# A change to a kernel

A Trainium2 kernel in raw Bass. Each change is traced through the code before it is run; then its result is given, and at the end why.

## The inputs

From the reference program:

~~~python
kernel_name = 'mk_hybrid_d1_jaxref_r8_58bbe9'
~~~

The reference program's inputs, by name, type and shape:

~~~text
L0_attn_a_x: float32 [16, 256, 128]
L0_attn_a_wq: float32 [16, 64, 128]
L0_attn_a_wk: float32 [16, 64, 128]
L0_attn_a_wv: float32 [16, 64, 128]
L0_attn_a_wo: float32 [128, 1024]
L0_attn_b_Wq: float32 [128, 128]
L0_attn_b_Wk: float32 [128, 128]
L0_attn_b_Wv: float32 [128, 128]
L0_attn_b_Wo: float32 [128, 128]
L0_attn_b_bo: float32 [128]
L0_ffn_slot_init: float32 [64, 128]
L0_ffn_w1: float32 [256, 64]
L0_ffn_b1: float32 [64]
L0_ffn_w2: float32 [64, 64]
L0_ffn_b2: float32 [64]
L0_ffn_tau: float32 [1]
L0_ffn_Wih: float32 [384, 128]
L0_ffn_Whh: float32 [384, 128]
L0_ffn_bih: float32 [384]
L0_ffn_bhh: float32 [384]
L0_ffn_wq: float32 [128, 32]
L0_ffn_bq: float32 [32]
L0_ffn_wk: float32 [128, 32]
L0_ffn_bk: float32 [32]
L0_ffn_wv: float32 [128, 128]
L0_ffn_bv: float32 [128]
L0_ffn_ln_g: float32 [128]
L0_ffn_ln_b: float32 [128]
L0_ffn_wvp: float32 [128, 128]
L0_ffn_bvp: float32 [128]
L0_ffn_wo: float32 [128, 128]
L0_ffn_bo: float32 [128]
~~~

## The kernel

This version passes the check below. Parts that the changes do not touch are left out, as marked.

~~~python
import concourse.bass as bass
from concourse import mybir
from contextlib import ExitStack
import numpy as np
F32 = mybir.dt.float32
F16 = mybir.dt.float16
BF16 = mybir.dt.bfloat16
ACT = mybir.ActivationFunctionType
ALU = mybir.AluOpType
X_AXIS = mybir.AxisListType.X
NB, SEQ, D = 16, 256, 128
NT = NB * SEQ // 128
QT = SEQ // 128
H = 16
EA = 64
EB = D // H
GA = H // 4
NS, TOPK, DQ, DH = 64, 8, D // 4, D // 2
EPS = 1e-5
V_UP = 32.0
CHUNKS = 2
CB = NB // CHUNKS
CT = CB * QT
PAIRS = CB // 2
MASKED = -1e30
LARGEST = 3e38
TAKEN = -3e38
W = EA + 1
ROLLS = H // 2
HV = 10
TB = 8
class Chain:
    def __init__(self, eng, sem):
        self.eng, self.sem, self.count, self.looped = eng, sem, 0, 0
    def link(self, ins):
        self.count += 1
        ins.then_inc(self.sem, 1)
        self.eng.wait_ge(self.sem, self.looped + self.count)
    def enter(self, trip, per):
        self.looped, self.before, self.per = trip * per, self.count, per
    def leave(self, trips):
        assert self.count - self.before == self.per, (self.count - self.before, self.per)
        self.looped, self.count = 0, self.before + trips * self.per
def a_steps(first=False, last=False):
    steps = []
    for g in range(GA):
        prepare = not (last and g == GA - 1)
        def put(cond, *new):
            steps.extend((kind, g, n) for kind, n in new if cond)
        put(True, ("exps", 0))
        put(prepare, ("qk", 0))
        put(True, ("exps", 1))
        put(prepare, ("qk", 1))
        put(True, ("mask", 0), ("exps", 2), ("mask", 1))
        put(g == 1 and not first, ("project", 0))
        put(prepare, ("max", 0), ("v", 0))
        put(True, ("mask", 2))
        put(prepare, ("max", 1))
        put(True, ("pv", 0))
        put(prepare, ("max", 2))
        put(True, ("pv", 1))
        put(not (first and g == 0), ("turn", 0))
        put(g == 1 and not last, ("norm", 0))
        put(g == 2 and not last, ("apply", 0), ("xt", 0))
        put(prepare, ("maxrow", 0))
        put(True, ("normal", 0))
    return steps
def b_steps(par, former=True, before=True, ahead=True, ahead2=True):
    one, two = ahead, ahead2
    steps = []
    def put(cond, *names):
        if cond:
            steps.extend((n[0], par, n[1]) if isinstance(n, tuple) else (n, par, 0) for n in names)
    put(True, "soft")
    put(one, "v", ("roll", 0), ("roll", 1))
    put(before, "project")
    put(former, ("gather", 1))
    put(one, ("roll", 2))
    put(before, ("projects", 1))
    put(former, "normal")
    put(one, ("roll", 3))
    put(True, "sumexp")
    put(before, ("projects", 2))
    put(one, ("roll", 4))
    put(former, "expand")
    put(True, ("weigh", 0), ("weigh", 1))
    put(before, ("projects", 3))
    put(one, ("dots", 0), ("roll", 5))
    put(before, "add")
    put(two, "norm")
    put(True, ("weigh", 2))
    put(one, ("roll", 6), ("flip", 0))
    put(two, "apply")
    put(one, ("roll", 7))
    put(two, "xt")
    put(one, ("dots", 1))
    put(True, ("gather", 0))
    put(two, "qk")
    put(one, ("flip", 1))
    return steps
A_PROLOGUE = [("norm", 3, 0), ("apply", 3, 0), ("xt", 3, 0), ("qk", 3, 0), ("qk", 3, 1), ("v", 3, 0),
              ("max", 3, 0), ("max", 3, 1), ("max", 3, 2), ("maxrow", 3, 0)]
A_EPILOGUE = [("turn", 0, 0), ("project", 0, 0)]
B_PROLOGUE = [("norm", 0, 0), ("apply", 0, 0), ("xt", 0, 0), ("qk", 0, 0), ("v", 1, 0)]
for m in range(ROLLS):
    B_PROLOGUE += [("roll", 1, m)] + ([("dots", 1, m // 4)] if m % 4 == 3 else [])
B_PROLOGUE += [("flip", 1, 0), ("flip", 1, 1), ("norm", 1, 0), ("apply", 1, 0), ("xt", 1, 0), ("qk", 1, 0)]
B_EPILOGUE = []
for par in range(2):
    B_EPILOGUE += [("project", par, 0)] + [("projects", par, m) for m in range(1, 4)] + [("add", par, 0)]
    if par == 0:
        B_EPILOGUE += [("gather", par, 1), ("normal", par, 0), ("expand", par, 0)]
R_STEPS = ("qk", "v", "turn", "project", "xt", "maxrow")
def fills_of(steps):
    return [s for s in steps if s[0] in R_STEPS]
A_PLAN = [(A_PROLOGUE, -1, None), (a_steps(first=True), 0, None), (a_steps(), 1, NB - 2),
          (a_steps(last=True), NB - 1, None), (A_EPILOGUE, NB, None)]
B_PLAN = [(B_PROLOGUE, -1, None), (b_steps(0, former=False, before=False) + b_steps(1, before=False), 0, None),
          (b_steps(0) + b_steps(1), 1, NB // 2 - 2),
          (b_steps(0, ahead2=False) + b_steps(1, ahead=False, ahead2=False), NB // 2 - 1, None),
          (B_EPILOGUE, NB // 2, None)]
F_PLAN = [("stats", 0), ("stats", 1), ("apply", 0), ("hidden", 0), ("apply", 1), ("logits", 0), ("hidden", 1),
          ("logits", 1), ("top", 0), ("alpha", 0), ("read", 0), ("top", 1), ("slots", 0), ("inputs", 0), ("alpha", 1),
          ("read", 1), ("gates", 0), ("slots", 1), ("inputs", 1)]
LATER = ["gates", "candidate", "new", "qkv", "scores", "probs", "attend", "ynorm", "values", "out"]
for n in range(1, len(LATER) + 1):
    F_PLAN += [(LATER[m], c) for m, c in ((n, 0), (n - 1, 1)) if m < len(LATER)]
class Fill:
    def __init__(self, number, looped, former):
        self.bank, self.count, self.former = number % 2, number + 1 + looped, former
def run_plan(eng, plan, do, chain=None, per=0):
    number, history = 0, []
    for steps, index, trips in plan:
        mine = fills_of(steps)
        if trips:
            assert len(mine) % 2 == 0 and [f[0] for f in history[-2:]] == mine[-2:]
            with eng.Fori(0, trips) as i:
                if chain:
                    chain.enter(i, per)
                past, k = [(f, index - 1 + i) for f in mine[-2:]], 0
                for step in steps:
                    fill = None
                    if step[0] in R_STEPS:
                        fill = Fill(number + k, i * len(mine), past[-2])
                        past.append((step, index + i))
                        k += 1
                    do(step, index + i, fill)
            if chain:
                chain.leave(trips)
            history += [(f, index + trips - 1) for f in mine]
            number += trips * len(mine)
        else:
            for step in steps:
                fill = None
                if step[0] in R_STEPS:
                    fill = Fill(number, 0, history[-2] if len(history) >= 2 else None)
                    history.append((step, index))
                    number += 1
                do(step, index, fill)
PACK_NAMES = {
# ... lines 161 to 168 left out
def build(nc, x_in, w_in, shapes, out):
    ctx = ExitStack()
    with ctx:
        def sb(name, shape, dt=F32, stage=ctx):
            return stage.enter_context(nc.sbuf_tensor(name, shape, dt))
        def sem(name):
            return ctx.enter_context(nc.semaphore(name))
# ... lines 176 to 199 left out
        X = sb("X", [128, NT, D])
        stats, mv = sb("stats", [128, NT, 6]), sb("mv", [128, NT, 2])
        veps, rstd = sb("veps", [128, NT]), sb("rstd", [128, NT])
# ... lines 203 to 207 left out
        f_xs = [sb(f"f_xs{c}", [128, CT, D + 1]) for c in range(CHUNKS)]
        f_p = [sb(f"f_p{c}", [128, PAIRS, 2 * NS]) for c in range(CHUNKS)]
        with ExitStack() as in_f:
# ... lines 211 to 214 left out
            CHUNK_BUFFERS = {
# ... lines 216 to 243 left out
        PS = [ctx.enter_context(nc.psum_tensor(f"PS{i}", [128, 512], F32)) for i in range(8)]
        R, T, M, O = PS[0:2], PS[2:4], PS[4:6], PS[6:8]
# ... lines 246 to 251 left out
        def mm3(pe, dst, ah, al, bh, bl, start, stop):
            pe.matmul(dst, ah, bh, start=start, stop=False, skip_group_check=True)
            pe.matmul(dst, ah, bl, start=False, stop=False, skip_group_check=True)
            return pe.matmul(dst, al, bh, start=False, stop=stop, skip_group_check=True)
        def wait(eng, semaphore, value):
            if not (isinstance(value, int) and value <= 0):
                eng.wait_ge(semaphore, value)
        def one_tile(t):
            return slice(t, t + 1) if isinstance(t, int) else bass.ds(t, 1)
        def norm_stats(dve, link, X, tile, n, o=0):
            for t in range(n):
                ins = dve.bn_stats(stats[:, o + t, :], X[:, one_tile(tile + t), :].rearrange("p a d -> p (a d)"))
            link(ins)
            dve.memset(gate[:, :], 0.0)
            for t in range(n):
                ins = dve.bn_aggr(mv[:, o + t, :], stats[:, o + t, :])
            return ins
        def norm_rstd(pool, link, n, o=0):
            link(pool.tensor_tensor(veps[:, o:o + n], mv[:, o:o + n, 1], eps[:, 0:n], ALU.add))
            return pool.tensor_tensor(rstd[:, o:o + n], veps[:, o:o + n], minus_half[:, 0:n], ALU.pow)
        def norm_apply(dve, X, tile, n, dst, o=0):
            for t in range(n):
                ins = dve.tensor_scalar(dst[:, t, 0:D], X[:, one_tile(tile + t), :].rearrange("p a d -> p (a d)"),
                                        mv[:, o + t, 0:1], rstd[:, o + t:o + t + 1], ALU.subtract, ALU.mult)
            return ins
        a_filled = sem("a_filled")
        a_stats, a_rstd, a_normed = sem("a_stats"), sem("a_rstd"), sem("a_normed")
        a_xh, a_xl = sem("a_xh"), sem("a_xl")
        a_hi, a_lo, a_values, a_maxrow = sem("a_hi"), sem("a_lo"), sem("a_values"), sem("a_maxrow")
        a_max_mm, a_maxed = sem("a_max_mm"), sem("a_maxed")
        a_exp_mm, a_exped, a_masked = sem("a_exp_mm"), sem("a_exped"), sem("a_masked")
        a_pv, a_normal, a_turned, a_added = sem("a_pv"), sem("a_normal"), sem("a_turned"), sem("a_added")
        def a_read(step, b):
            kind, g, j = step
            u = GA * b + g
            return {"qk": (a_lo, 2 * (u + 1) + j + 1), "v": (a_values, u + 2), "maxrow": (a_maxrow, u + 2),
                    "turn": (a_turned, u), "project": (a_added, b), "xt": (a_xl, b + 2)}[kind]
        def bank3(g, j):
            return (3 * g + j) % 2
        a_even = sem("a_even")
        def evens(u, exps):
            return 2 * u + exps + 1
        def a_tensor(pe):
            def do(step, b, fill):
                kind, g, j = step
                u = GA * b + g
# ... lines 298 to 405 left out
        def a_scalar(act):
            def do(step, b, fill):
                kind, g, j = step
                u = GA * b + g
                me, nx = g % 2, (g + 1) % 2
                if kind in ("xt", "qk", "v", "turn"):
                    act.wait_ge(a_filled, fill.count)
                    src = R[fill.bank]
                if kind == "xt":
                    act.activation(xh[:, :], src[:, 0:SEQ], ACT.Copy).then_inc(a_xh, 1)
                elif kind == "qk":
                    act.activation(a_qk_h[:, nx, j, :, :].rearrange("p z t -> p (z t)"), src[:, :],
                                   ACT.Copy).then_inc(a_hi, 1)
                elif kind == "v":
                    act.activation(a_v[:, nx, :, :, 0:EA], src[:, :].rearrange("p (t h e) -> p t h e", t=QT, h=4),
                                   ACT.Copy, scale=1.0 / V_UP).then_inc(a_values, 1)
                elif kind == "exps":
                    act.wait_ge(a_exp_mm, 3 * u + j + 1)
                    act.activation(a_p[:, me, j, :], T[bank3(g, j)][:, :], ACT.Exp,
                                   scale=EA ** -0.5).then_inc(a_exped, 1)
                elif kind == "turn":
                    c = 2 * ((g - 1) % GA)
                    act.activation(a_ot[:, c:c + 2, :], src[:, :].rearrange("p (c t) -> p c t", c=2),
                                   ACT.Copy).then_inc(a_turned, 1)
            run_plan(act, A_PLAN, do)
        def a_vector(dve, chain):
            link = chain.link
            def do(step, b, fill):
                kind, g, j = step
                u = GA * b + g
                me, nx = g % 2, (g + 1) % 2
                if kind == "norm":
                    if isinstance(b, int) and b == 0:
                        dve.wait_ge(x_late, 16)
                    norm_stats(dve, link, X, (b + 1) * QT, QT).then_inc(a_stats, 1)
                elif kind == "apply":
                    dve.wait_ge(a_rstd, b + 2)
                    norm_apply(dve, X, (b + 1) * QT, QT, xn).then_inc(a_normed, 1)
                elif kind == "xt":
                    dve.wait_ge(a_xh, b + 2)
                    dve.tensor_tensor(xl[:, :], R[fill.bank][:, 0:SEQ], xh[:, :], ALU.subtract).then_inc(a_xl, 1)
                elif kind == "qk":
                    dve.wait_ge(a_hi, 2 * (u + 1) + j + 1)
                    dve.tensor_tensor(a_qk_l[:, nx, j, :, :].rearrange("p z t -> p (z t)"), R[fill.bank][:, :],
                                      a_qk_h[:, nx, j, :, :].rearrange("p z t -> p (z t)"),
                                      ALU.subtract).then_inc(a_lo, 1)
                elif kind == "max":
                    dve.wait_ge(a_max_mm, 3 * (u + 1) + j + 1)
                    dst = a_nm[:, nx, 0, :] if j == 0 else a_nm[:, nx, 1, j - 1:4:2]
                    dve.tensor_reduce(dst, M[bank3(g + 1, j)][:, :].rearrange("p (h k) -> p h k", h=4 if j == 0 else 2),
                                      X_AXIS, ALU.max, negate=True).then_inc(a_maxed, 1)
                elif kind == "maxrow":
                    dve.wait_ge(a_filled, fill.count)
                    dve.tensor_copy(a_nmt[:, nx, :], RB16[fill.bank][0:4, 0:SEQ]).then_inc(a_maxrow, 1)
                elif kind == "mask":
                    dve.wait_ge(a_exped, 3 * u + j + 1)
                    p = a_p[:, me, j, :].rearrange("p (h q) -> p h q", h=2 if j < 2 else 4)[:, :, 0:128]
                    dve.tensor_tensor(p, p, w["limit_k"][:, 0:2 if j < 2 else 4, :], ALU.min).then_inc(a_masked, 1)
                elif kind == "normal":
                    dve.wait_ge(a_pv, 2 * u + 2)
                    for q in range(QT):
                        o = O[q][:, 0:4 * W].rearrange("p (h e) -> p h e", h=4)
                        ins = dve.reciprocal(a_rs[:, q, :], o[:, :, EA:EA + 1].rearrange("p h a -> p (h a)"))
                    link(ins)
                    for q in range(QT):
                        o = O[q][:, 0:4 * W].rearrange("p (h e) -> p h e", h=4)
                        ins = dve.tensor_tensor(a_o[:, me, q, :, :], o[:, :, 0:EA],
                                                a_rs[:, q, :].unsqueeze(2).to_broadcast([128, 4, EA]), ALU.mult)
                    ins.then_inc(a_normal, 1)
                elif kind == "project":
                    dve.wait_ge(a_filled, fill.count)
                    xb = X[:, bass.ds((b - 1) * QT, QT), :]
                    dve.tensor_tensor(xb, R[fill.bank][:, 0:SEQ].rearrange("p (t d) -> p t d", t=QT), xb,
                                      ALU.add).then_inc(a_added, 1)
            run_plan(dve, A_PLAN, do, chain, 1 + GA)
            dve.wait_ge(a_added, NB)
        def a_gpsimd(pool, chain):
            def do(step, b, fill):
                if step[0] == "norm":
                    pool.wait_ge(a_stats, b + 2)
                    norm_rstd(pool, chain.link, QT).then_inc(a_rstd, 1)
            run_plan(pool, A_PLAN, do, chain, 1)
        b_filled = sem("b_filled")
        b_stats, b_rstd, b_normed = sem("b_stats"), sem("b_rstd"), sem("b_normed")
        b_xh, b_xl, b_hi, b_lo, b_values = sem("b_xh"), sem("b_xl"), sem("b_hi"), sem("b_lo"), sem("b_values")
        b_rolled, b_multiplied, b_dotted = sem("b_rolled"), sem("b_multiplied"), sem("b_dotted")
        b_shifted, b_exped, b_weighed, b_normal = sem("b_shifted"), sem("b_exped"), sem("b_weighed"), sem("b_normal")
        b_raised, b_flipped = sem("b_raised"), sem("b_flipped")
        b_gathered, b_expanded, b_added = sem("b_gathered"), sem("b_expanded"), sem("b_added")
        def rolled_values(par, t, h0, n):
            v = b_v[:, par, t, h0:h0 + 1, 0:1]
            return bass.AP(v.tensor, v.offset, [list(v.ap[0]), [EB, n], [1, EB], [EB, H]])
        def rolled_exps(par, t, h0, n):
            x = b_e[:, par, t, 0:1, h0:h0 + 1]
            return bass.AP(x.tensor, x.offset, [list(x.ap[0]), [1, n], [0, EB], [H, H]])
        def b_read(step, i):
            kind, par, j = step
            b = 2 * i + par
            return {"qk": (b_lo, b + 3), "v": (b_values, b + 2), "project": (b_added, b - 1), "xt": (b_xl, b + 3)}[kind]
        def b_tensor(pe):
            bank = [None]
            def do(step, i, fill):
                kind, par, j = step
                b = 2 * i + par
# ... lines 510 to 575 left out
        def b_scalar(act):
            def do(step, i, fill):
                kind, par, j = step
                b = 2 * i + par
                if kind in ("xt", "qk", "v"):
                    act.wait_ge(b_filled, fill.count)
                    src = R[fill.bank]
                if kind == "xt":
                    act.activation(xh[:, :], src[:, 0:SEQ], ACT.Copy).then_inc(b_xh, 1)
                elif kind == "qk":
                    act.activation(b_qt[:, par, :], src[:, 0:SEQ], ACT.Copy)
                    act.activation(b_kh[:, par, :], src[:, SEQ:2 * SEQ], ACT.Copy).then_inc(b_hi, 1)
                elif kind == "v":
                    wait(act, b_weighed, 3 * b)
                    for n in range(2):
                        ins = act.activation(b_v[:, 1 - par, :, n * H:(n + 1) * H, :].rearrange("p t h e -> p t (h e)"),
                                             src[:, 0:SEQ].rearrange("p (t c) -> p t c", t=QT), ACT.Copy)
                    ins.then_inc(b_values, 1)
                elif kind == "dots":
                    act.wait_ge(b_dotted, 2 * (b + 1) + j + 1)
                    act.activation(b_st[:, j, :], M[j][:, :], ACT.Copy).then_inc(b_raised, 1)
                elif kind == "soft":
                    act.wait_ge(b_shifted, b + 1)
                    act.activation(b_e[:, par, :, :, :], b_e[:, par, :, :, :], ACT.Exp, scale=EB ** -0.5).then_inc(b_exped, 1)
                elif kind == "expand":
                    act.wait_ge(b_normal, b)
                    wait(act, b_added, b - 2)
                    for r in range(TB):
                        for t in range(QT):
                            ins = act.activation(b_ox[:, 1 - par, t, :, :, r], b_o[:, t, :, :].rearrange("p h e -> p e h"),
                                                 ACT.Copy, scale=w["rowmask"][:, r:r + 1])
                    ins.then_inc(b_expanded, 1)
            run_plan(act, B_PLAN, do)
        def b_vector(dve, chain):
            link, bank = chain.link, [None]
            def do(step, i, fill):
                kind, par, j = step
                b = 2 * i + par
                if kind == "norm":
                    norm_stats(dve, link, X, (b + 2) * QT, QT).then_inc(b_stats, 1)
                elif kind == "apply":
                    dve.wait_ge(b_rstd, b + 3)
                    norm_apply(dve, X, (b + 2) * QT, QT, xn).then_inc(b_normed, 1)
                elif kind == "xt":
                    dve.wait_ge(b_xh, b + 3)
                    dve.tensor_tensor(xl[:, :], R[fill.bank][:, 0:SEQ], xh[:, :], ALU.subtract).then_inc(b_xl, 1)
                elif kind == "qk":
                    dve.wait_ge(b_hi, b + 3)
                    dve.tensor_tensor(b_kl[:, par, :], R[fill.bank][:, SEQ:2 * SEQ], b_kh[:, par, :],
                                      ALU.subtract).then_inc(b_lo, 1)
                elif kind == "roll":
                    dve.wait_ge(b_rolled, ROLLS * (b + 1) + j + 1)
                    if j % 4 == 0:
                        wait(dve, b_dotted, 2 * b + j // 4 + 1)
# ... lines 630 to 654 left out
                elif kind == "gather":
                    dve.wait_ge(b_weighed, 3 * b if j else 3 * b + 1)
                    ins = dve.tensor_reduce(b_s[:, par ^ j, j, :], b_w8[:, j, :, :, :].rearrange("p h e s -> p (h e) s"),
                                            X_AXIS, ALU.add)
# ... lines 659 to 670 left out
                elif kind == "add":
                    projected, count = bank[0]
                    dve.wait_ge(b_filled, count)
                    for t in range(QT):
                        for m in range(QT):
                            xb = X[64 * t:64 * t + 64, bass.ds((b - 2) * QT + m, 1), :].rearrange("p a d -> p (a d)")
                            ins = dve.tensor_tensor(xb, projected[64 * m:64 * m + 64, t * 128:(t + 1) * 128], xb,
                                                    ALU.add)
                    ins.then_inc(b_added, 1)
            run_plan(dve, B_PLAN, do, chain, 2 * 6)
            dve.wait_ge(b_added, NB)
        def b_gpsimd(pool, chain):
            def do(step, i, fill):
                kind, par, j = step
                b = 2 * i + par
                if kind == "norm":
                    pool.wait_ge(b_stats, b + 3)
                    norm_rstd(pool, chain.link, QT).then_inc(b_rstd, 1)
                elif kind == "weigh":
                    t, heads = ((0, range(HV, H)), (1, range(0, H // 2)), (1, range(H // 2, H)))[j]
                    if j == 0:
                        pool.wait_ge(b_exped, b + 1)
                        pool.wait_ge(b_values, b + 1)
                        wait(pool, b_gathered, b)
                    elif j == 1:
                        wait(pool, b_normal, b)
                    for h in heads:
                        ins = pool.tensor_tensor(b_w8[:, t, h, :, :],
                                                 b_v[:, par, t, h:h + H, :].rearrange("p s e -> p e s"),
                                                 b_e[:, par, t, :, h].unsqueeze(1).to_broadcast([128, EB, H]), ALU.mult)
                    ins.then_inc(b_weighed, 1)
            run_plan(pool, B_PLAN, do, chain, 2)
        f = {n: sem("f_" + n) for n in (
            "stats", "rstd", "normed", "xt_mm", "xt_ev", "h_mm", "gelu", "logit_mm", "shifted", "logit_exp",
            "alpha", "alt_mm", "alt_ev", "si_mm", "si", "sit_mm", "sit", "gi_mm", "gates", "gates_tanh", "n_in",
            "n_tanh", "new", "qkv_mm", "q", "kv", "score_mm", "score", "score_exp", "prob", "pt_mm", "pt", "y_mm",
            "y", "yt_mm", "yt", "so_mm", "so", "out_mm", "added", "ystats", "yrstd")}
        GROUPS = CT // 4
        def f_order(t):
            b, q = divmod(t, QT)
            return (b // 2) * 4 + q * 2 + b % 2
        def f_plan(do, rep):
            for kind, c in F_PLAN:
                do(kind, c, c + rep * CHUNKS + 1)
        def f_banks(c):
            return PS[4 * c:4 * c + 4], (PS[6:8], PS[4:6])[c]
        def f_tensor(pe, rep):
            def do(kind, c, k):
                v = chunk[c]
                B, L = f_banks(c)
                if kind == "hidden":
                    pe.wait_ge(f["normed"], k)
                    for n in range(GROUPS):
                        wait(pe, f["xt_ev"], (k - 1) * GROUPS + n - 1 if (c or n >= 2) else 0)
                        for t in range(4):
                            ins = pe.transpose(PS[n % 2][:, t * 128:(t + 1) * 128], v["xs"][:, 4 * n + t, 0:D], ident[:, :])
                        ins.then_inc(f["xt_mm"], 1)
                        if n >= 1:
                            router(pe, c, k, n - 1)
                    router(pe, c, k, GROUPS - 1)
                elif kind == "logits":
                    for t in range(CT):
                        if t % 4 == 0:
                            pe.wait_ge(f["gelu"], (k - 1) * GROUPS + t // 4 + 1)
                        o = f_order(t)
                        ins = pe.matmul(L[o // 8][:, (o % 8) * NS:(o % 8 + 1) * NS], f_h[:, t * 128:(t + 1) * 128],
                                        w2s[:, :], start=True, stop=True)
                    ins.then_inc(f["logit_mm"], 1)
                elif kind == "read":
                    pe.wait_ge(f["alpha"], k)
                    for p in range(PAIRS):
                        for par in range(2):
                            for q in range(QT):
                                ins = pe.matmul(B[p // 2][64 * par:64 * par + 64, (p % 2) * 129:(p % 2) * 129 + 129],
                                                v["al"][:, 4 * p + 2 * q + par, :], v["xs"][:, 4 * p + 2 * par + q, :],
                                                start=q == 0, stop=q == QT - 1)
                    ins.then_inc(f["si_mm"], 1)
                    for n in range(CT // 2):
                        ins = pe.transpose(B[2 + n // 4][:, (n % 4) * 128:(n % 4 + 1) * 128],
                                           v["al"][:, 2 * n:2 * n + 2, :].rearrange("p a s -> p (a s)"), ident[:, :])
                    ins.then_inc(f["alt_mm"], 1)
                elif kind == "inputs":
                    pe.wait_ge(f["si"], k)
                    for p in range(PAIRS):
                        ins = pe.transpose(B[0][:, p * 128:(p + 1) * 128], v["si"][:, p, :], ident[:, :])
                    ins.then_inc(f["sit_mm"], 1)
                    pe.wait_ge(f["sit"], k)
                    pe.wait_ge(f["alt_ev"], k)
                    for n in range(3):
                        ins = pe.matmul(B[1 + n][:, :], w["wih_t"][:, n * 128:(n + 1) * 128], v["sit"][:, :],
                                        start=True, stop=True)
                    ins.then_inc(f["gi_mm"], 1)
                elif kind == "qkv":
                    pe.wait_ge(f["new"], k)
                    pe.matmul(B[0][0:DQ, :], w["wq"][:, :], v["sn"][:, :], start=True, stop=True)
                    pe.matmul(B[1][0:DQ, :], w["wk"][:, :], v["sn"][:, :], start=True, stop=True)
                    for p in range(PAIRS):
                        pe.matmul(B[2][:, p * 128:(p + 1) * 128], v["sn"][:, p * 128:(p + 1) * 128], w["wv"][:, :],
                                  start=True, stop=False)
                        ins = pe.matmul(B[2][:, p * 128:(p + 1) * 128], ones[0:1, :], w["bv"][:, :],
                                        start=False, stop=True)
                    ins.then_inc(f["qkv_mm"], 1)
                elif kind == "scores":
                    pe.wait_ge(f["q"], k)
                    pe.wait_ge(f["kv"], k)
                    for p in range(PAIRS):
                        for par in range(2):
                            sl = slice(p * 128 + par * 64, p * 128 + par * 64 + 64)
                            ins = pe.matmul(B[3][64 * par:64 * par + 64, p * NS:(p + 1) * NS], v["q"][:, sl], v["k"][:, sl],
                                            start=True, stop=True)
                    ins.then_inc(f["score_mm"], 1)
                elif kind == "probs":
                    pe.wait_ge(f["prob"], k)
# ... lines 784 to 814 left out
            def router(pe, c, k, n):
                pe.wait_ge(f["xt_ev"], (k - 1) * GROUPS + n + 1)
                wait(pe, f["gelu"], (k - 1) * GROUPS + n - 1 if (c or n >= 2) else 0)
                pe.matmul(PS[2 + n % 2][0:DH, :], w["w1a"][:, :], f_xt[:, n * 512:(n + 1) * 512],
                          start=True, stop=True).then_inc(f["h_mm"], 1)
            f_plan(do, rep)
        def f_scalar(act, rep):
            def do(kind, c, k):
                v = chunk[c]
                B = f_banks(c)[0]
                if kind == "hidden":
                    for n in range(GROUPS + 1):
                        if n < GROUPS:
                            act.wait_ge(f["xt_mm"], (k - 1) * GROUPS + n + 1)
                            act.activation(f_xt[:, n * 512:(n + 1) * 512], PS[n % 2][:, :], ACT.Copy).then_inc(f["xt_ev"], 1)
                        if n == 0 and c:
                            act.wait_ge(f["logit_mm"], k - 1)
                        if n >= 1:
                            act.wait_ge(f["h_mm"], (k - 1) * GROUPS + n)
                            act.activation(f_h[0:DH, (n - 1) * 512:n * 512], PS[2 + (n - 1) % 2][0:DH, :], ACT.Gelu,
                                           bias=c1[:, :]).then_inc(f["gelu"], 1)
                elif kind == "alpha":
                    act.wait_ge(f["shifted"], k)
                    act.activation(f_e[:, :, :], f_e[:, :, :], ACT.Exp).then_inc(f["logit_exp"], 1)
                elif kind == "read":
                    act.wait_ge(f["alt_mm"], k)
                    for n in range(2):
                        ins = act.activation(v["alt"][:, 4 * n:4 * n + 4, :].rearrange("p a s -> p (a s)"), B[2 + n][:, :],
                                             ACT.Copy)
                    ins.then_inc(f["alt_ev"], 1)
                elif kind == "inputs":
                    act.wait_ge(f["sit_mm"], k)
                    act.activation(v["sit"][:, :], B[0][:, :], ACT.Copy).then_inc(f["sit"], 1)
                elif kind == "gates":
                    act.wait_ge(f["gates"], k)
                    act.activation(v["r"][:, :], v["r"][:, :], ACT.Tanh, scale=0.5)
                    act.activation(v["zg"][:, :], v["zg"][:, :], ACT.Tanh, scale=0.5).then_inc(f["gates_tanh"], 1)
                elif kind == "candidate":
                    act.wait_ge(f["n_in"], k)
                    act.activation(v["n"][:, :], v["n"][:, :], ACT.Tanh, bias=w["bih"][:, 2:3]).then_inc(f["n_tanh"], 1)
                elif kind == "qkv":
                    act.wait_ge(f["qkv_mm"], k)
                    act.activation(v["q"][:, :], B[0][0:DQ, :], ACT.Identity, bias=w["bq"][:, :]).then_inc(f["q"], 1)
                elif kind == "scores":
                    act.wait_ge(f["score"], k)
                    act.activation(v["s"][:, :, :], v["s"][:, :, :], ACT.Exp, scale=DQ ** -0.5).then_inc(f["score_exp"], 1)
                elif kind == "probs":
                    act.wait_ge(f["pt_mm"], k)
                    act.activation(v["pt"][:, :], B[0][:, :], ACT.Copy).then_inc(f["pt"], 1)
                elif kind == "ynorm":
                    act.wait_ge(f["yt_mm"], k)
                    act.activation(v["yt"][:, :], B[2][:, :], ACT.Copy).then_inc(f["yt"], 1)
                elif kind == "values":
                    act.wait_ge(f["so_mm"], k)
                    act.activation(v["so"][:, :, :].rearrange("p a d -> p (a d)"), B[3][:, :], ACT.Copy).then_inc(f["so"], 1)
            f_plan(do, rep)
        def f_vector(dve, rep, chain):
            link = chain.link
            def pairs(ap):
                return ap.rearrange("p (a d) -> p a d", a=PAIRS)
            def slots(ap):
                return ap.rearrange("p (b s) -> p b s", s=NS)
            def do(kind, c, k):
                v = chunk[c]
                B, L = f_banks(c)
                if kind == "stats":
                    norm_stats(dve, link, X, c * CT, CT, c * CT).then_inc(f["stats"], 1)
                elif kind == "apply":
                    dve.wait_ge(f["rstd"], k)
                    norm_apply(dve, X, c * CT, CT, v["xs"], c * CT).then_inc(f["normed"], 1)
                elif kind == "top":
                    dve.wait_ge(f["logit_mm"], k)
                    for t in range(CT):
                        ins = dve.max(f_v8[:, t, :], L[t // 8][:, (t % 8) * NS:(t % 8 + 1) * NS])
                    link(ins)
                    for n in range(2):
                        ins = dve.tensor_tensor(f_e[:, 8 * n:8 * n + 8, :], L[n][:, :].rearrange("p (t s) -> p t s", t=8),
                                                f_v8[:, 8 * n:8 * n + 8, 0:1].to_broadcast([128, 8, NS]), ALU.subtract)
                    ins.then_inc(f["shifted"], 1)
                    for t in range(CT):
                        ins = dve.match_replace(f_z[:, t, :], f_v8[:, t, :], L[t // 8][:, (t % 8) * NS:(t % 8 + 1) * NS],
                                                TAKEN)
                    link(ins)
                elif kind == "alpha":
                    dve.wait_ge(f["logit_exp"], k)
                    link(dve.scalar_tensor_tensor(v["al"][:, :, :], f_z[:, :, :], TAKEN, f_e[:, :, :],
                                                  ALU.is_equal, ALU.mult))
                    link(dve.tensor_reduce(f_sum[:, :], v["al"][:, :, :], X_AXIS, ALU.add))
                    link(dve.reciprocal(f_sum[:, :], f_sum[:, :]))
                    dve.tensor_tensor(v["al"][:, :, :], v["al"][:, :, :], f_sum[:, :].unsqueeze(2).to_broadcast([128, CT, NS]),
                                      ALU.mult).then_inc(f["alpha"], 1)
                elif kind == "slots":
                    dve.wait_ge(f["si_mm"], k)
                    for n in range(2):
                        si = B[n][:, 0:258].rearrange("p (a d) -> p a d", a=2)
# ... lines 910 to 913 left out
                    for n in range(2):
                        si = B[n][:, 0:258].rearrange("p (a d) -> p a d", a=2)
                        ins = dve.tensor_tensor(v["si"][:, 2 * n:2 * n + 2, :], si[:, :, 0:D],
                                                v["den"][:, 2 * n:2 * n + 2].unsqueeze(2).to_broadcast([128, 2, D]), ALU.mult)
                    ins.then_inc(f["si"], 1)
                elif kind == "gates":
                    dve.wait_ge(f["gi_mm"], k)
                    for n, dst in ((0, v["r"]), (1, v["zg"])):
                        ins = dve.tensor_tensor(slots(dst[:, :]), slots(B[1 + n][:, :]),
                                                gate_h[:, n:n + 1, :].to_broadcast([128, CB, NS]), ALU.add)
                    ins.then_inc(f["gates"], 1)
                elif kind == "candidate":
                    dve.wait_ge(f["gates_tanh"], k)
                    link(dve.scalar_tensor_tensor(slots(v["t"][:, :]), slots(v["r"][:, :]), 1.0,
                                                  hn_half[:, :].unsqueeze(1).to_broadcast([128, CB, NS]),
                                                  ALU.add, ALU.mult))
                    dve.tensor_tensor(v["n"][:, :], B[3][:, :], v["t"][:, :], ALU.add).then_inc(f["n_in"], 1)
                elif kind == "new":
                    dve.wait_ge(f["n_tanh"], k)
                    link(dve.tensor_tensor(slots(v["t"][:, :]), w["slot_t"][:, :].unsqueeze(1).to_broadcast([128, CB, NS]),
                                           slots(v["n"][:, :]), ALU.subtract))
                    link(dve.scalar_tensor_tensor(v["zg"][:, :], v["zg"][:, :], 1.0, v["t"][:, :], ALU.add, ALU.mult))
                    dve.scalar_tensor_tensor(v["sn"][:, :], v["zg"][:, :], 0.5, v["n"][:, :],
                                             ALU.mult, ALU.add).then_inc(f["new"], 1)
                elif kind == "qkv":
                    dve.wait_ge(f["qkv_mm"], k)
                    dve.tensor_scalar(v["k"][:, :], B[1][0:DQ, :], w["bk"][:, :], None, ALU.add)
                    dve.tensor_copy(v["v"][:, :, :], pairs(B[2][:, :])).then_inc(f["kv"], 1)
                elif kind == "scores":
                    dve.wait_ge(f["score_mm"], k)
                    sc = pairs(B[3][:, 0:PAIRS * NS])
                    link(dve.tensor_reduce(v["m"][:, :], sc, X_AXIS, ALU.max))
                    dve.tensor_tensor(v["s"][:, :, :], sc, v["m"][:, :].unsqueeze(2).to_broadcast([128, PAIRS, NS]),
                                      ALU.subtract).then_inc(f["score"], 1)
                elif kind == "probs":
                    dve.wait_ge(f["score_exp"], k)
                    link(dve.tensor_reduce(v["rs"][:, :], v["s"][:, :, :], X_AXIS, ALU.add))
                    link(dve.reciprocal(v["rs"][:, :], v["rs"][:, :]))
                    for par in range(2):
                        p = slice(64 * par, 64 * par + 64)
                        ins = dve.tensor_tensor(v["p"][p, :, par * NS:(par + 1) * NS], v["s"][p, :, :],
                                                v["rs"][p, :].unsqueeze(2).to_broadcast([64, PAIRS, NS]), ALU.mult)
                    ins.then_inc(f["prob"], 1)
                elif kind == "attend":
                    dve.wait_ge(f["y_mm"], k)
                    y = pairs(B[1][:, :])
                    for p in range(PAIRS):
                        ins = dve.bn_stats(stats[:, c * CT + p, :], y[:, p, :])
                    link(ins)
                    for p in range(PAIRS):
                        ins = dve.bn_aggr(mv[:, c * CT + p, :], stats[:, c * CT + p, :])
                    ins.then_inc(f["ystats"], 1)
                elif kind == "ynorm":
                    dve.wait_ge(f["yrstd"], k)
                    for p in range(PAIRS):
                        n = c * CT + p
                        ins = dve.tensor_scalar(v["y"][:, p, :], pairs(B[1][:, :])[:, p, :], mv[:, n, 0:1], rstd[:, n:n + 1],
                                                ALU.subtract, ALU.mult)
                    ins.then_inc(f["y"], 1)
                elif kind == "out":
                    for n in range(4):
                        pp, par = divmod(n, 2)
                        dve.wait_ge(f["out_mm"], (k - 1) * 4 + n + 1)
                        t = c * CT + 8 * pp
                        xs = X[:, t:t + 8, :].rearrange("p (a r q) d -> p a r (q d)", a=2, r=2)[:, :, par, :]
                        dve.tensor_tensor(xs, B[n][:, :].rearrange("p (a e) -> p a e", a=2), xs,
                                          ALU.add).then_inc(f["added"], 1)
            f_plan(do, rep)
            dve.wait_ge(f["added"], (rep + 1) * CHUNKS * 4)
        def f_gpsimd(pool, rep, chain):
            def do(kind, c, k):
                if kind == "stats":
                    pool.wait_ge(f["stats"], k)
                    norm_rstd(pool, chain.link, CT, c * CT).then_inc(f["rstd"], 1)
                elif kind == "attend":
                    pool.wait_ge(f["ystats"], k)
                    norm_rstd(pool, chain.link, PAIRS, c * CT).then_inc(f["yrstd"], 1)
            f_plan(do, rep)
        def set_tensor(pe):
            pe.wait_ge(w_loaded, 16 * 2)
            for n in range(3):
                pe.matmul(PS[4][:, n * NS:(n + 1) * NS], w["whh_t"][:, n * 128:(n + 1) * 128], w["slot_t"],
                          start=True, stop=True)
            pe.matmul(PS[5][:, 0:1], w["slot"], ones[0:NS, 0:1], start=True, stop=True)
            pe.matmul(PS[6][:, 0:1], w["wvp"], w["ln_b"], start=True, stop=True)
            pe.matmul(PS[7][:, 0:128], w["wvp_t"], w["wo"], start=True, stop=True).then_inc(set_mm, 1)
            pe.wait_ge(set_ev, 1)
            pe.matmul(PS[4][0:DH, 0:1], w["w1b"], slot_mean[:, :], start=True, stop=True)
            pe.matmul(PS[5][0:1, 0:128], cmid[:, :], w["wo"], start=True, stop=True).then_inc(set_mm, 1)
            pe.wait_ge(consts_set, 1)
        def set_vector(dve, link):
# ... lines 1005 to 1020 left out
            dve.tensor_tensor(c1[:, :], PS[4][0:DH, 0:1], w["b1"], ALU.add)
            dve.tensor_tensor(crow[:, :], PS[5][0:1, 0:128], w["bo"], ALU.add).then_inc(consts_set, 1)
        block = ctx.enter_context(nc.Block())
        @block.sync
        def _(sp):
            early = 2 * QT
            sp.dma_start(X[:, 0:early, :], x_in[:, 0:early, :]).then_inc(x_early, 16)
            for n in ("first", "masks", "limit"):
                sp.dma_start(packs[n][:, :], w_in[n]).then_inc(a_loaded, 16)
            sp.dma_start(X[:, early:NT, :], x_in[:, early:NT, :]).then_inc(x_late, 16)
            for n in ("rest", "rolls"):
                sp.dma_start(packs[n][:, :], w_in[n]).then_inc(w_loaded, 16)
            for c in range(CHUNKS):
                sp.wait_ge(f["added"], (CHUNKS + c + 1) * 4)
                sp.dma_start(out[:, c * CT:(c + 1) * CT, :], X[:, c * CT:(c + 1) * CT, :]).then_inc(stored, 16)
            sp.wait_ge(stored, 16 * CHUNKS)
        @block.gpsimd
        def _(pool):
# ... lines 1039 to 1053 left out
        def _(act):
            act.wait_ge(dve_set, 1)
            a_scalar(act)
            act.wait_ge(consts_set, 1)
            f_scalar(act, 0)
            b_scalar(act)
            f_scalar(act, 1)
# ... lines 1061 to 1079 left out
        def _(pe):
            pe.wait_ge(pool_set, 1)
            pe.wait_ge(dve_set, 1)
            a_tensor(pe)
            set_tensor(pe)
            f_tensor(pe, 0)
            b_tensor(pe)
            f_tensor(pe, 1)
def token_of_partition():
    return np.array([16 * h + 8 * t + r for t in range(2) for h in range(8) for r in range(8)])
# ... lines 1090 to 1109 left out
def kernel(**inputs):
    import concourse.bacc as bacc
    from concourse.bass_utils import run_bass_kernel_spmd
    def get(name):
        return np.asarray(inputs[name])
    def ffn(name):
        return get("L0_ffn_" + name)
    def column(v):
        return v.reshape(-1, 1)
    def flat_t(v):
        return v.reshape(H * EA, D).T
# ... lines 1121 to 1145 left out
    x_in = nc.dram_tensor("x_dram", list(x.shape), F32, kind="ExternalInput").ap()
    w_in = {}
    for pack, names in PACK_NAMES.items():
# ... lines 1149 to 1155 left out
        w_in[pack] = nc.dram_tensor(pack + "_dram", list(a.shape), mybir.dt.from_np(a.dtype), kind="ExternalInput").ap()
    out = nc.dram_tensor("out_dram", list(x.shape), F32, kind="ExternalOutput").ap()
# ... lines 1158 to 1163 left out
~~~

## The check

Each version is built for the chip and then run in the instruction-level simulator with its race detector on. The run must end, and the outputs must be finite and agree with the reference within bounds. A version can fail by a data race, a semaphore race, a deadlock, NaN or inf, wrong values, a read of memory that it has not written, or a refusal by the build. The simulator fills memory that was never written with NaN and refuses most reads of bytes that still belong to an earlier tile. The race detector takes semaphore waits and drains, with what follows from them, as order. Queue order serves between TensorE's matmuls and transposes, except in the row-tile case below; on another engine it does not order a compute instruction's write after an earlier compute instruction's read, whatever the distance. It also counts as data races, when nothing orders them, two engines on one PSUM bank and 32-partition quadrant, reads included; two matmuls from different row tiles of one tiling mode into one bank and quadrant; and two Pool instructions in which different Q7 cores both read or both write the same 16 partitions, the cores being counted from each operand's start partition. A wait on an engine's compute instruction covers its earlier compute instructions. Most reads of SBUF or PSUM bytes last written under another tensor's name are refused, padding included.

## Change 1, to the kernel above

~~~diff
--- before.py
+++ after.py
@@ -64,6 +64,8 @@
         put(g == 2 and not last, ("apply", 0), ("xt", 0))
         put(prepare, ("maxrow", 0))
         put(True, ("normal", 0))
+        put(last and g == 2, ("ffn_stats", 0))
+        put(last and g == 3, ("ffn_apply", 0))
     return steps
 def b_steps(par, former=True, before=True, ahead=True, ahead2=True):
     one, two = ahead, ahead2
@@ -105,11 +107,9 @@
 for m in range(ROLLS):
     B_PROLOGUE += [("roll", 1, m)] + ([("dots", 1, m // 4)] if m % 4 == 3 else [])
 B_PROLOGUE += [("flip", 1, 0), ("flip", 1, 1), ("norm", 1, 0), ("apply", 1, 0), ("xt", 1, 0), ("qk", 1, 0)]
-B_EPILOGUE = []
-for par in range(2):
-    B_EPILOGUE += [("project", par, 0)] + [("projects", par, m) for m in range(1, 4)] + [("add", par, 0)]
-    if par == 0:
-        B_EPILOGUE += [("gather", par, 1), ("normal", par, 0), ("expand", par, 0)]
+B_EPILOGUE = ([("project", 0, 0)] + [("projects", 0, m) for m in range(1, 4)] +
+              [("gather", 0, 1), ("normal", 0, 0), ("ffn_stats", 0, 0), ("add", 0, 0), ("expand", 0, 0),
+               ("ffn_apply", 0, 0), ("project", 1, 0)] + [("projects", 1, m) for m in range(1, 4)] + [("add", 1, 0)])
 R_STEPS = ("qk", "v", "turn", "project", "xt", "maxrow")
 def fills_of(steps):
     return [s for s in steps if s[0] in R_STEPS]
@@ -119,7 +119,7 @@
           (b_steps(0) + b_steps(1), 1, NB // 2 - 2),
           (b_steps(0, ahead2=False) + b_steps(1, ahead=False, ahead2=False), NB // 2 - 1, None),
           (B_EPILOGUE, NB // 2, None)]
-F_PLAN = [("stats", 0), ("stats", 1), ("apply", 0), ("hidden", 0), ("apply", 1), ("logits", 0), ("hidden", 1),
+F_PLAN = [("stats", 1), ("hidden", 0), ("apply", 1), ("logits", 0), ("hidden", 1),
           ("logits", 1), ("top", 0), ("alpha", 0), ("read", 0), ("top", 1), ("slots", 0), ("inputs", 0), ("alpha", 1),
           ("read", 1), ("gates", 0), ("slots", 1), ("inputs", 1)]
 LATER = ["gates", "candidate", "new", "qkv", "scores", "probs", "attend", "ynorm", "values", "out"]
@@ -274,6 +274,21 @@
                 ins = dve.tensor_scalar(dst[:, t, 0:D], X[:, one_tile(tile + t), :].rearrange("p a d -> p (a d)"),
                                         mv[:, o + t, 0:1], rstd[:, o + t:o + t + 1], ALU.subtract, ALU.mult)
             return ins
+        f = {n: sem("f_" + n) for n in (
+            "stats", "rstd", "normed", "xt_mm", "xt_ev", "h_mm", "gelu", "logit_mm", "shifted", "logit_exp",
+            "alpha", "alt_mm", "alt_ev", "si_mm", "si", "sit_mm", "sit", "gi_mm", "gates", "gates_tanh", "n_in",
+            "n_tanh", "new", "qkv_mm", "q", "kv", "score_mm", "score", "score_exp", "prob", "pt_mm", "pt", "y_mm",
+            "y", "yt_mm", "yt", "so_mm", "so", "out_mm", "added", "ystats", "yrstd")}
+        def early_norm(dve, link, kind, rep):
+            k = rep * CHUNKS + 1
+            if kind == "ffn_stats":
+                norm_stats(dve, link, X, 0, CT, CT).then_inc(f["stats"], 1)
+            else:
+                dve.wait_ge(f["rstd"], k)
+                norm_apply(dve, X, 0, CT, f_xs[0], CT).then_inc(f["normed"], 1)
+        def early_rstd(pool, link, rep):
+            pool.wait_ge(f["stats"], rep * CHUNKS + 1)
+            norm_rstd(pool, link, CT, CT).then_inc(f["rstd"], 1)
         a_filled = sem("a_filled")
         a_stats, a_rstd, a_normed = sem("a_stats"), sem("a_rstd"), sem("a_normed")
         a_xh, a_xl = sem("a_xh"), sem("a_xl")
@@ -434,7 +449,9 @@
                 kind, g, j = step
                 u = GA * b + g
                 me, nx = g % 2, (g + 1) % 2
-                if kind == "norm":
+                if kind in ("ffn_stats", "ffn_apply"):
+                    early_norm(dve, link, kind, 0)
+                elif kind == "norm":
                     if isinstance(b, int) and b == 0:
                         dve.wait_ge(x_late, 16)
                     norm_stats(dve, link, X, (b + 1) * QT, QT).then_inc(a_stats, 1)
@@ -481,7 +498,9 @@
             dve.wait_ge(a_added, NB)
         def a_gpsimd(pool, chain):
             def do(step, b, fill):
-                if step[0] == "norm":
+                if step[0] == "ffn_stats":
+                    early_rstd(pool, chain.link, 0)
+                elif step[0] == "norm":
                     pool.wait_ge(a_stats, b + 2)
                     norm_rstd(pool, chain.link, QT).then_inc(a_rstd, 1)
             run_plan(pool, A_PLAN, do, chain, 1)
@@ -611,7 +630,9 @@
             def do(step, i, fill):
                 kind, par, j = step
                 b = 2 * i + par
-                if kind == "norm":
+                if kind in ("ffn_stats", "ffn_apply"):
+                    early_norm(dve, link, kind, 1)
+                elif kind == "norm":
                     norm_stats(dve, link, X, (b + 2) * QT, QT).then_inc(b_stats, 1)
                 elif kind == "apply":
                     dve.wait_ge(b_rstd, b + 3)
@@ -683,7 +704,9 @@
             def do(step, i, fill):
                 kind, par, j = step
                 b = 2 * i + par
-                if kind == "norm":
+                if kind == "ffn_stats":
+                    early_rstd(pool, chain.link, 1)
+                elif kind == "norm":
                     pool.wait_ge(b_stats, b + 3)
                     norm_rstd(pool, chain.link, QT).then_inc(b_rstd, 1)
                 elif kind == "weigh":
@@ -700,11 +723,6 @@
                                                  b_e[:, par, t, :, h].unsqueeze(1).to_broadcast([128, EB, H]), ALU.mult)
                     ins.then_inc(b_weighed, 1)
             run_plan(pool, B_PLAN, do, chain, 2)
-        f = {n: sem("f_" + n) for n in (
-            "stats", "rstd", "normed", "xt_mm", "xt_ev", "h_mm", "gelu", "logit_mm", "shifted", "logit_exp",
-            "alpha", "alt_mm", "alt_ev", "si_mm", "si", "sit_mm", "sit", "gi_mm", "gates", "gates_tanh", "n_in",
-            "n_tanh", "new", "qkv_mm", "q", "kv", "score_mm", "score", "score_exp", "prob", "pt_mm", "pt", "y_mm",
-            "y", "yt_mm", "yt", "so_mm", "so", "out_mm", "added", "ystats", "yrstd")}
         GROUPS = CT // 4
         def f_order(t):
             b, q = divmod(t, QT)
@@ -720,6 +738,8 @@
                 B, L = f_banks(c)
                 if kind == "hidden":
                     pe.wait_ge(f["normed"], k)
+                    if c == 0:
+                        pe.wait_ge((a_added, b_added)[rep], NB)
                     for n in range(GROUPS):
                         wait(pe, f["xt_ev"], (k - 1) * GROUPS + n - 1 if (c or n >= 2) else 0)
                         for t in range(4):
@@ -878,10 +898,10 @@
                 v = chunk[c]
                 B, L = f_banks(c)
                 if kind == "stats":
-                    norm_stats(dve, link, X, c * CT, CT, c * CT).then_inc(f["stats"], 1)
+                    norm_stats(dve, link, X, c * CT, CT).then_inc(f["stats"], 1)
                 elif kind == "apply":
                     dve.wait_ge(f["rstd"], k)
-                    norm_apply(dve, X, c * CT, CT, v["xs"], c * CT).then_inc(f["normed"], 1)
+                    norm_apply(dve, X, c * CT, CT, v["xs"]).then_inc(f["normed"], 1)
                 elif kind == "top":
                     dve.wait_ge(f["logit_mm"], k)
                     for t in range(CT):
@@ -984,7 +1004,7 @@
             def do(kind, c, k):
                 if kind == "stats":
                     pool.wait_ge(f["stats"], k)
-                    norm_rstd(pool, chain.link, CT, c * CT).then_inc(f["rstd"], 1)
+                    norm_rstd(pool, chain.link, CT).then_inc(f["rstd"], 1)
                 elif kind == "attend":
                     pool.wait_ge(f["ystats"], k)
                     norm_rstd(pool, chain.link, PAIRS, c * CT).then_inc(f["yrstd"], 1)
~~~

### Trace

1. The hunks in order.
- a_steps: adds `ffn_stats` at g=2 and `ffn_apply` at g=3, only with `last`.
- B_EPILOGUE: gather and normal now precede `add` of par 0. Both ffn steps are added, one on each side of add and expand.
- F_PLAN: drops `("stats", 0)` and `("apply", 0)`.
- Helpers: the `f` semaphores are created earlier. `early_norm` and `early_rstd` use `stats`, `mv`, `veps`, `rstd` columns 16..31, X tiles 0..15 and `f_xs[0]`.
- a_vector, a_gpsimd, b_vector, b_gpsimd: dispatch of the new kinds.
- f_tensor hidden: PE also waits for `a_added` or `b_added` at NB when c is 0.
- f_vector and f_gpsimd: chunk 1 normalization uses columns 0..15.

2. Sizes. CB=8, CT=16, NT=32. `norm_stats(dve, link, X, 0, CT, CT)` covers tiles 0..15 and stats columns 16..31 of 32. Pool takes `eps[:, 0:16]` and `minus_half[:, 0:16]`, the same width as before. All are in bounds, and `tensor_scalar` gets fp32 SBUF operands exactly as before.

3. Can a new link upset the loop counts? `chain.enter` and `leave` run only for entries with trips. `a_steps(last=True)` has trips None and B_EPILOGUE has trips None, so the asserts on 1+GA, 1, 12 and 2 see nothing new. The new links count on as plain Python integers. `fills_of` ignores the new kinds, so the R bank parity stays.

4. Semaphore values. Rep 0: `ffn_stats` makes stats 1, and Pool waits `rep * CHUNKS + 1` = 1 and makes rstd 1. DVE waits rstd 1 and makes normed 1. Then `("stats", 1)` has k = 1+0+1 = 2, giving 2, 2, 2. Rep 1 gives 3 in the epilogue and 4 in F. Each semaphore has one incrementing engine, and hidden waits normed k = 1, 2, 3, 4. No value is skipped or doubled.

5. Can it deadlock in A? DVE issues `ffn_stats` without an outside wait. Pool has finished its norm steps (the last iteration has none) and reaches `early_rstd`. DVE's `ffn_apply` at g=3 waits only on that. PE's wait `a_added` >= 16 is met by project in iterations 1..15 plus the epilogue, which is 16. DVE needs nothing from PE's F phase before that. B: add at b=2..17 also gives 16, and Pool's remaining step after its weighs is `early_rstd`. No cycle.

6. Is X for chunk 0 final at `ffn_stats`? In A, project at b writes tiles `(b - 1) * QT`. Tiles 14 and 15 are written at b=8, and `ffn_stats` runs at b=15. DVE queue order alone is not visibility, since the Trainium skill's Vector page says its DRAIN does not make a read after write safe. Many `link(ins)` waits in `normal` lie between, each covering the earlier DVE instructions. In B, add writes `(b - 2) * QT`, so tiles 14 and 15 are written at b=9, and the reads come at b=16. Later adds write tiles 28..31. The values are right.

7. Stats columns. A and B norms use columns 0..1, so the early columns 16..31 do not clash with them. Within norm_stats the link orders bn_stats before bn_aggr, and the stats semaphore orders Pool after. Then `("stats", 1)` overwrites columns 0..15. The A readers of mv and rstd 0..1 were norm_apply on DVE, covered by subsequent links. Pool's reads were covered by DVE's wait on `a_rstd`.

8. Attend still uses `c * CT + p`: chunk 0 writes columns 0..3, which now belong to chunk 1's norm. Could chunk 1's apply still be reading? `apply` 1 increments normed, PE waits for it at `hidden` 1, and PE's later chunk 0 attend work gives `y_mm`, on which DVE waits before bn_stats. The reads are closed by that path. Chunk 1's attend writes 16..19, last read by `ffn_apply`, closed through normed 1. In rep 1 `ffn_stats` rewrites 16..31, and the rep 0 ynorm reads precede `dve.wait_ge(f["added"], (rep + 1) * CHUNKS * 4)`.

9. `f_xs[0]` lives in ctx, outside `in_f`, so A or B stage buffers do not lie on it. `ffn_apply` writes `dst[:, t, 0:D]`. Column D is set in left-out lines, at disjoint bytes. Rep 1's write follows rep 0's PE reads through the `added` wait. PE's transposes wait on normed.

10. PSUM at hidden 0. Transposes write PS[0] and PS[1], the R banks. Normed 1 now comes before the A epilogue, so without more order DVE's project read could collide. `pe.wait_ge((a_added, b_added)[rep], NB)` covers it: it is the last DVE read, and ACT's turn read is before it by a_turned. PS[2..3] were read before pv and normal, also covered. In B the last add reads R, covered by b_added 16. The stage buffers reused by `f_xt` are written by ACT after xt_mm, hence after the same wait. `c1` is guarded by ACT's `consts_set`, and L banks by PE's `consts_set`.

11. B_EPILOGUE reorder. Project 0 still precedes add 0, and project 1 follows it, so the single `bank[0]` used by add is not overwritten early. ACT expand at b=16 waits b_normal 16 and b_added 14, which add at b=15 supplies. PE's relative order is unchanged.

12. Does the earlier `normal` at b=16 overwrite `b_o` while ACT's expand at b=15 reads it? Formerly add at b=16 waited on `b_filled`, after PE's project, which consumes the expansion. That wait now comes later than normal. The gather's `b_weighed` 48 comes from Pool and does not cover expand. In the steady plan normal also precedes add, but rolls there may carry the order indirectly. The `normal` branch lies in left-out lines of b_vector, so whether it waits on `b_expanded` itself is not visible. This stays an open risk, not a demonstrated race.

13. Neighbours. `gate` memsets are separated by links on later bn_stats. The unseen tensor dispatchers a_tensor and b_tensor receive the new kinds. Their branches are left out, and no printed line gives them a catch-all.

14. Weighing. Printed lines close the counts, columns, X values and PSUM reuse. The riskiest new access visible is PE's early start on R banks, closed by the added NB wait. The remaining doubt is `b_o` in step 12, which would be a data race if the hidden branch has no wait. The forecast is a pass.

Verdict before the run: it passes the check (chance of passing: 66 in 100).

### Result

The version passed the check.

## Why change 1 passed

A near version failed with a data race:

~~~text
PsumBankConflict: PSUM bank conflict (core 0): DVE READ(PS1) and the earlier PE WRITE(PS1) both use PSUM bank 1, partitions 0-31, and nothing orders them: the earlier instruction is PE instruction #6890 and engine DVE is only synchronized with PE instructions through #6882.
Prior Instruction I-5053 :  PE Matmult out=[dt.float32@PS1_set+384:[[512, 128], [1, 128]]] in=[dt.float32@w_first_set:[[3200, 128], [1, 128]], dt.float32@f_xs0_set+903:[[2064, 128], [1, 128]]] start_tensor_calc=True stop_tensor_calc=True is_transpose=True tile_size=(128, 128) tile_position=(0, 0)  update:S[f_xt_mm]++1
[cut]
~~~

From that version to this one:

~~~diff
--- before.py
+++ after.py
@@ -739,4 +739,6 @@
                 if kind == "hidden":
                     pe.wait_ge(f["normed"], k)
+                    if c == 0:
+                        pe.wait_ge((a_added, b_added)[rep], NB)
                     for n in range(GROUPS):
                         wait(pe, f["xt_ev"], (k - 1) * GROUPS + n - 1 if (c or n >= 2) else 0)
~~~

Before the change, chunk 0's normalization ran on DVE after `dve.wait_ge(a_added, NB)` or `dve.wait_ge(b_added, NB)`. PE's `pe.wait_ge(f["normed"], k)` therefore also implied that DVE had finished its last residual read of the R banks. The change raises normed before the last `project` (rep 0) or last `add` (rep 1), so that implication is lost. The added `pe.wait_ge((a_added, b_added)[rep], NB)` restores it: both counts reach 16 only after the final DVE read of `R`.

The near version lacks only that wait. Its named PE write is the transpose at `f_xs0_set+903` = 7 * 129, into `PS1_set+384`: group 1, t=3, the instruction that increments `f_xt_mm`. #6890 is 8 past #6882, matching eight transposes after the last PE work DVE had synchronized with. The message does not name the DVE reader, but the printed order leaves rep 1's last `add`. In rep 0, PE runs `set_tensor` before `f_tensor` and there waits for `consts_set`. DVE raises that at the end of `set_vector`, which reads what `set_tensor` wrote, so it comes after the A phase and its last `project`.

The rule comes from the message and the PSUM page: two engines on one bank and quadrant need an order, reads included. Chunk 0's early columns 16..31 stay apart from the A and B norm columns 0..1, and X tiles 0..15 are final by b=8 in A and b=9 in B. No chip run is shown.

The trace in hindsight. The forecast was right. Step 10 decided it: it saw that early normed no longer protects the R banks and closed that with the NB wait, which the near run confirms for rep 1. Its account of rep 0 is off: the `consts_set` wait in `set_tensor` already orders the last `project` read before PE's transposes, so the NB wait is redundant there and is needed only in rep 1. Step 12 rested on the left-out `normal` branch, and step 13 on the left-out dispatch in a_tensor and b_tensor. The pass settles both for the simulator: no race on `b_o` was reported and the new kinds did no harm. How the hidden branch orders `b_o` against `expand` remains unprinted.

To carry over. When a producer step moves ahead of other work on its engine, list what its semaphore used to imply for the consumer, especially the last reads of PSUM banks the consumer will overwrite, and check that another wait now covers each.
